# A change to a kernel

A Trainium2 kernel in Tile for eight cores. Each change is traced through the code before it is run; then its result is given, and at the end why.

## The inputs

From the reference program:

~~~python
kernel_name = 'mk_conv_seq_d2_conv_nchw1024_r2_ce673d'
~~~

The reference program's inputs, by name, type and shape, before any split over the cores:

~~~text
x: bfloat16 [32, 512, 14, 14]
L0_conv_w1: bfloat16 [128, 512, 1, 1]
L0_conv_b1: bfloat16 [128]
L0_conv_g1: bfloat16 [128]
L0_conv_be1: bfloat16 [128]
L0_conv_w2: bfloat16 [128, 128, 3, 3]
L0_conv_b2: bfloat16 [128]
L0_conv_g2: bfloat16 [128]
L0_conv_be2: bfloat16 [128]
L0_conv_w3: bfloat16 [512, 128, 1, 1]
L0_conv_b3: bfloat16 [512]
L0_conv_g3: bfloat16 [512]
L0_conv_be3: bfloat16 [512]
L0_conv_residual_scale: bfloat16 [1]
L1_conv_w1: bfloat16 [128, 512, 1, 1]
L1_conv_w2: bfloat16 [128, 128, 3, 3]
L1_conv_w3: bfloat16 [512, 128, 1, 1]
L1_conv_bias1b: bfloat16 [1]
L1_conv_bias2a: bfloat16 [1]
L1_conv_bias2b: bfloat16 [1]
L1_conv_bias3a: bfloat16 [1]
L1_conv_bias3b: bfloat16 [1]
L1_conv_rscale: bfloat16 [1]
L1_conv_rbias: bfloat16 [1]
~~~

## The kernel

This version passes the check below.

~~~python
from contextlib import ExitStack
import numpy as np
import concourse.bass as bass
import concourse.tile as tile
from concourse import mybir
from concourse.libnrt import (
    PhysicalAddress,
    get_dma_mask_from_physical,
    logical_to_physical_core_id,
)
BF = mybir.dt.bfloat16
F32 = mybir.dt.float32
ACTF = mybir.ActivationFunctionType
ALU = mybir.AluOpType
AX = mybir.AxisListType
ET = mybir.EngineType
N_CORES = 8
IMGS = 4
HW = 196
NJ = 4
NPIX = 32 * HW
EPS = 1e-5
def input_shard_spec():
    return {"x": (("core_a", "core_b", "hbm"), None, None, None)}
def kernel(tc, ins, outs):
    nc = tc.nc
    out = outs[0]
    x = ins["x"]
    GROUPS = [list(range(N_CORES))]
    const = np.zeros((128, 136), np.float32)
    const[:, :128] = np.eye(128)
    for r in range(16):
        if r % 2 == 0:
            const[r, 128] = 1.0 / NPIX
            const[r, 129] = -1.0 / NPIX
        else:
            const[r, 130] = 1.0 / NPIX
    const[16, 130] = 1.0
    for r in range(32):
        const[r, 131] = 1.0 / NPIX
        const[r, 132 + r % 4] = 1.0 / NPIX
    const[32, 132:136] = 1.0
    const_dram = nc.inline_tensor(const)
    with ExitStack() as ctx:
        sb = ctx.enter_context(tc.sbuf_pool(name="sb", bufs=1))
        ps = ctx.enter_context(tc.psum_pool(name="ps", bufs=1))
        def bank(i, name, shape=(128, 512), dt=F32):
            return ps.tile(list(shape), dt, tag=f"b{i}", bufs=1, name=name)
        xs = [sb.tile([128, NJ, HW], BF, name=f"x{n}") for n in range(IMGS)]
        w1n = [sb.tile([128, 512], BF, name=f"w1n{l}") for l in range(2)]
        w2n = [sb.tile([128, 1152], BF, name=f"w2n{l}") for l in range(2)]
        w3n = [sb.tile([128, 512], BF, name=f"w3n{l}") for l in range(2)]
        cst = sb.tile([128, 136], F32, name="cst")
        identb = sb.tile([128, 128], BF, name="identb")
        gb = sb.tile([128, 12], BF, name="gb")
        gf = sb.tile([128, 12], F32, name="gf")
        scal = sb.tile([1, 8], BF, name="scal")
        ones = sb.tile([1, 128], BF, name="ones")
        junk = sb.tile([128, 512], BF, name="junk")
        junkv = sb.tile([128, 512], BF, name="junkv")
        recv = [sb.tile([17, 128], F32, name=f"recv{k}") for k in range(2)]
        recvm = sb.tile([32, 128], F32, name="recvm")
        recvq = sb.tile([33, 128], F32, name="recvq")
        slots = sb.tile([128, 28, NJ * HW], BF, name="slots")
        def col(name):
            return ins[name].rearrange("(p o) -> p o", o=1)
        def load_x(eng, n):
            eng.dma_start(
                out=xs[n][:].rearrange("p j f -> p (j f)"),
                in_=x[n].rearrange("(p j) h w -> p (j h w)", p=128),
            )
        def load_w(eng, l, which):
            if which == 3:
                eng.dma_start(
                    out=w3n[l][:],
                    in_=ins[f"L{l}_conv_w3"].rearrange("(p j) i h w -> p (j i h w)", j=NJ),
                )
            else:
                t = (w1n if which == 1 else w2n)[l]
                eng.dma_start(
                    out=t[:], in_=ins[f"L{l}_conv_w{which}"].rearrange("o i h w -> o (i h w)")
                )
        for t in recv:
            nc.vector.memset(t[:], EPS)
        nc.vector.memset(recvq[:], EPS)
        nc.gpsimd.memset(identb[:], 1.0)
        nc.gpsimd.affine_select(
            out=identb[:], in_=identb[:], compare_op=ALU.is_equal, fill=0.0, base=0,
            pattern=[[-1, 128]], channel_multiplier=1,
        )
        load_w(nc.sync, 0, 1)
        load_x(nc.scalar, 0)
        load_x(nc.sync, 1)
        load_x(nc.scalar, 2)
        load_x(nc.sync, 3)
        nc.gpsimd.dma_start(out=cst[:], in_=const_dram[:, :])
        load_w(nc.sync, 0, 2)
        load_w(nc.sync, 0, 3)
        for c, nm in enumerate(["L0_conv_g1", "L0_conv_be1", "L0_conv_g2", "L0_conv_be2"]):
            nc.sync.dma_start(out=gb[:, c : c + 1], in_=col(nm))
        for c, nm in enumerate(["L0_conv_g3", "L0_conv_be3"]):
            nc.sync.dma_start(
                out=gb[:, 4 + 4 * c : 8 + 4 * c], in_=ins[nm].rearrange("(p j) -> p j", j=NJ)
            )
        SC = [
            "L0_conv_residual_scale",
            "L1_conv_bias1b",
            "L1_conv_bias2a",
            "L1_conv_bias2b",
            "L1_conv_bias3a",
            "L1_conv_bias3b",
            "L1_conv_rscale",
            "L1_conv_rbias",
        ]
        for c, nm in enumerate(SC):
            nc.sync.dma_start(out=scal[:, c : c + 1], in_=col(nm))
        a1p = [sb.tile([128, 16, 16], BF, name=f"a1p{n}") for n in range(IMGS)]
        c1p = [sb.tile([128, 16, 16], BF, name=f"c1p{n}") for n in range(IMGS)]
        w1t = [sb.tile([128, NJ, 128], BF, name=f"w1t{l}") for l in range(2)]
        w2t = [sb.tile([128, 9, 128], BF, name=f"w2t{l}") for l in range(2)]
        w3t = [sb.tile([128, NJ, 128], BF, name=f"w3t{l}") for l in range(2)]
        sc = sb.tile([128, 8], F32, name="sc")
        sp = sb.tile([128, 2], F32, name="sp")
        g3 = sb.tile([128, 8], F32, name="g3")
        lb = sb.tile([128, 4], F32, name="lb")
        qa = sb.tile([128, 4], F32, name="qa")
        qb = sb.tile([128, 4], F32, name="qb")
        tiny = sb.tile([128, 2], F32, name="tiny")
        w1v = [w1n[l][:].rearrange("o (p j) -> o j p", j=NJ) for l in range(2)]
        w2v = [w2n[l][:].rearrange("o (i t) -> o t i", t=9) for l in range(2)]
        w3v = [w3n[l][:].rearrange("p (j i) -> p j i", j=NJ) for l in range(2)]
        with tc.collective(
            replica_groups=GROUPS,
            shared_outs=[
                recv[0][0:16, :], recv[1][0:16, :], recvm[:], recvq[0:32, :], slots[:],
            ],
            sems=4 + IMGS,
        ) as cc, tc.manual_schedule(engines={ET.PE, ET.Activation, ET.DVE}):
            nc.vector.memset(junk[:], 0.0)
            nc.vector.memset(ones[:], 1.0)
            nc.vector.memset(qb[:], 0.0)
            nc.vector.memset(tiny[:], 1.0)
            for t in a1p + c1p:
                nc.gpsimd.memset(t[:], 0.0)
            nc.scalar.activation(tiny[:, 1:2], tiny[:, 0:1], ACTF.Exp)
            def warm(p, k):
                for _ in range(k):
                    nc.tensor.matmul(
                        p[:, :], lhsT=junk[:, :128], rhs=junk[:], start=True, stop=True
                    )
            def transp(b, views, dst, engs):
                pt = bank(b, f"tr{nc.next_id()}", (128, 8, 128), BF)
                for i, v in enumerate(views):
                    nc.tensor.transpose(pt[:, i, :], v, identb[:])
                nb = len(views)
                if engs == "v":
                    nc.vector.tensor_copy(dst, pt[:, :nb, :])
                else:
                    nc.scalar.copy(dst, pt[:, :nb, :])
            def exchange(k, rows_ps, rsb, dst, np_):
                nc.vector.tensor_copy(rsb[:], rows_ps)
                inc = cc.remote_dma_broadcast_einops(
                    dst, rsb[:], remote_sem=cc.sems[k], repeat="R p c -> S (R p) c"
                )
                return inc
            def bn_params(k, inc, gcol, bcol, red):
                cc.wait_inc(cc.sems[k], inc, acquire=[recv[k][0:16, :]])
                nc.tensor.matmul(
                    red[:, 0:3], lhsT=recv[k][:], rhs=cst[0:17, 128:131], start=True, stop=True
                )
                pr = sb.tile([128, 8], F32, name=f"pr{k}")
                v, nmg, r, s, b, l = (pr[:, i : i + 1] for i in range(6))
                nc.vector.tensor_scalar(
                    out=v, in0=red[:, 0:1], scalar1=red[:, 1:2], scalar2=red[:, 2:3],
                    op0=ALU.mult, op1=ALU.add,
                )
                nc.vector.tensor_tensor(out=nmg, in0=red[:, 1:2], in1=gcol, op=ALU.mult)
                nc.scalar.activation(l, v, ACTF.Ln)
                nc.scalar.activation(r, l, ACTF.Exp, scale=-0.5)
                nc.vector.tensor_tensor(out=s, in0=r, in1=gcol, op=ALU.mult)
                nc.vector.tensor_scalar(
                    out=b, in0=r, scalar1=nmg, scalar2=bcol, op0=ALU.mult, op1=ALU.add
                )
                return s, b
            def sq_sum(p, st, n):
                nc.vector.reduce_sum(out=st[:, 0, n : n + 1], in_=p[:, :HW], axis=AX.X)
                nc.scalar.activation(
                    junkv[:, :HW], p[:, :HW], ACTF.Square, accum_out=st[:, 1, n : n + 1]
                )
            def rows_of(rows, st):
                for n in range(IMGS):
                    nc.tensor.matmul(
                        rows[0:2, :128], lhsT=st[:, :, n], rhs=cst[:, :128],
                        start=n == 0, stop=n == IMGS - 1,
                    )
            y1 = [bank(n, f"y1_{n}") for n in range(IMGS)]
            warm(y1[3], 4)
            transp(6, [w1v[0][:, j, :] for j in (0, 1)], w1t[0][:, 0:2, :], "v")
            transp(5, [w1v[0][:, j, :] for j in (2, 3)], w1t[0][:, 2:4, :], "a")
            st1 = sb.tile([128, 2, IMGS], F32, name="st1")
            rows1 = bank(7, "rows1")
            for n in range(IMGS):
                for j in range(NJ):
                    nc.tensor.matmul(
                        y1[n][:, :HW], lhsT=w1t[0][:, j, :], rhs=xs[n][:, j, :],
                        start=j == 0, stop=j == NJ - 1,
                    )
                if n < IMGS - 1:
                    warm(y1[3], 1)
                sq_sum(y1[n], st1, n)
            tr = bank(6, "trw2a", (128, 8, 128), BF)
            tr2 = bank(5, "trw2b", (128, 8, 128), BF)
            for t in range(5):
                nc.tensor.transpose(tr[:, t, :], w2v[0][:, t, :], identb[:])
            rows_of(rows1, st1)
            rsb1 = sb.tile([2, 128], F32, name="rsb1")
            inc = exchange(0, rows1[0:2, :128], rsb1, recv[0][0:16, :], 2)
            for t in range(5, 9):
                nc.tensor.transpose(tr2[:, t - 5, :], w2v[0][:, t, :], identb[:])
            nc.scalar.copy(w2t[0][:, 0:5, :], tr[:, 0:5, :])
            nc.vector.tensor_copy(w2t[0][:, 5:9, :], tr2[:, 0:4, :])
            tr3 = bank(4, "trw3", (128, 8, 128), BF)
            for j in range(NJ):
                nc.tensor.transpose(tr3[:, j, :], w3v[0][:, j, :], identb[:])
            nc.vector.tensor_copy(gf[:], gb[:])
            nc.scalar.copy(w3t[0][:], tr3[:, 0:4, :])
            wb = bank(6, "warm1")
            warm(wb, 5)
            red1 = bank(7, "red1")
            s1, b1 = bn_params(0, inc, gf[:, 0:1], gf[:, 1:2], red1)
            for w in (1, 2, 3):
                t = {1: w1n, 2: w2n, 3: w3n}[w][1]
                nc.gpsimd.tensor_copy(t[0:1, 0:1], b1[0:1, :])
                load_w(nc.sync, 1, w)
            def norm_relu(eng, dst, src, s, b, tmp, accum=None):
                if eng == "a":
                    nc.scalar.activation(dst, src, ACTF.Relu, bias=b, scale=s, accum_out=accum)
                else:
                    nc.vector.tensor_scalar(
                        out=tmp, in0=src, scalar1=s, scalar2=b, op0=ALU.mult, op1=ALU.add
                    )
            def img(ap):
                return ap.rearrange("p (h w) -> p h w", h=14)
            for n in range(IMGS):
                src = y1[n][:, :HW]
                if n % 2 == 0:
                    nc.scalar.activation(
                        a1p[n][:, 1:15, 1:15], img(src), ACTF.Relu, bias=b1, scale=s1
                    )
                else:
                    tmp = sb.tile([128, HW], F32, name=f"t1_{n}")
                    nc.vector.tensor_scalar(
                        out=tmp[:], in0=src, scalar1=s1, scalar2=b1, op0=ALU.mult, op1=ALU.add
                    )
                    nc.vector.tensor_scalar(
                        out=a1p[n][:, 1:15, 1:15], in0=img(tmp[:]), scalar1=0.0, scalar2=None,
                        op0=ALU.max,
                    )
            st2 = sb.tile([128, 2, IMGS], F32, name="st2")
            y2 = [bank(b, f"y2_{n}") for n, b in enumerate((4, 5, 0, 1))]
            rows2 = bank(7, "rows2")
            for n in range(IMGS):
                for t in range(9):
                    dy, dx = divmod(t, 3)
                    nc.tensor.matmul(
                        y2[n][:, :HW], lhsT=w2t[0][:, t, :],
                        rhs=a1p[n][:, dy : dy + 14, dx : dx + 14],
                        start=t == 0, stop=t == 8,
                    )
                sq_sum(y2[n], st2, n)
                if n == 1:
                    scp = bank(6, "scp", (128, 8))
                    nc.tensor.matmul(scp[:], lhsT=ones[:], rhs=scal[:], start=True, stop=True)
                    nc.vector.tensor_copy(sc[:], scp[:])
            tr = bank(6, "trw1", (128, 8, 128), BF)
            for j in range(NJ):
                nc.tensor.transpose(tr[:, j, :], w1v[1][:, j, :], identb[:])
            rows_of(rows2, st2)
            rsb2 = sb.tile([2, 128], F32, name="rsb2")
            inc = exchange(1, rows2[0:2, :128], rsb2, recv[1][0:16, :], 2)
            nc.vector.tensor_copy(w1t[1][:], tr[:, 0:4, :])
            tr = bank(2, "trw2c", (128, 8, 128), BF)
            tr2 = bank(3, "trw2d", (128, 8, 128), BF)
            for t in range(5):
                nc.tensor.transpose(tr[:, t, :], w2v[1][:, t, :], identb[:])
            for t in range(5, 9):
                nc.tensor.transpose(tr2[:, t - 5, :], w2v[1][:, t, :], identb[:])
            nc.scalar.activation(sp[:, 0:1], sc[:, 0:1], ACTF.Abs)
            nc.scalar.activation(sp[:, 0:1], sp[:, 0:1], ACTF.Exp, scale=-1.0)
            nc.scalar.activation(sp[:, 0:1], sp[:, 0:1], ACTF.Ln, bias=1.0)
            nc.scalar.copy(w2t[1][:, 0:5, :], tr[:, 0:5, :])
            nc.vector.tensor_copy(w2t[1][:, 5:9, :], tr2[:, 0:4, :])
            nc.vector.tensor_scalar(
                out=sp[:, 1:2], in0=sc[:, 0:1], scalar1=0.0, scalar2=sp[:, 0:1],
                op0=ALU.max, op1=ALU.add,
            )
            nc.vector.tensor_scalar(
                out=g3[:], in0=gf[:, 4:12], scalar1=sp[:, 1:2], scalar2=None, op0=ALU.mult
            )
            wb = bank(6, "warm2")
            warm(wb, 5)
            red2 = bank(7, "red2")
            s2, b2 = bn_params(1, inc, gf[:, 2:3], gf[:, 3:4], red2)
            xb = [sb.tile([128, 2, HW], F32, name=f"xb{n}") for n in range(IMGS)]
            for n in range(IMGS):
                for j in range(2):
                    nc.gpsimd.tensor_scalar(
                        out=xb[n][:, j, :], in0=xs[n][:, j, :], scalar1=g3[:, 4 + j : 5 + j],
                        scalar2=None, op0=ALU.add,
                    )
            a2 = sb.tile([128, IMGS, HW], BF, name="a2")
            asum = sb.tile([128, IMGS], F32, name="asum")
            zer = sb.tile([128, HW], BF, name="zer")
            nc.gpsimd.memset(zer[:], 0.0)
            def act2(n, eng):
                src = y2[n][:, :HW]
                if eng == "a":
                    nc.scalar.activation(
                        a2[:, n, :], src, ACTF.Relu, bias=b2, scale=s2,
                        accum_out=asum[:, n : n + 1],
                    )
                else:
                    tmp = sb.tile([128, HW], F32, name=f"t2_{n}")
                    nc.vector.tensor_scalar(
                        out=tmp[:], in0=src, scalar1=s2, scalar2=b2, op0=ALU.mult, op1=ALU.add
                    )
                    nc.vector.scalar_tensor_tensor(
                        out=a2[:, n, :], in0=tmp[:], scalar=0.0, in1=zer[:], op0=ALU.max,
                        op1=ALU.add, accum_out=asum[:, n : n + 1],
                    )
            act2(2, "a")
            act2(3, "v")
            act2(0, "a")
            act2(1, "v")
            y3b = {(1, 0): 2, (1, 1): 3, (1, 2): 6, (1, 3): 0, (0, 0): 1, (0, 1): 4, (0, 2): 5, (0, 3): 0}
            bn = sb.tile([128, 2, 4, 3], F32, name="bn")
            rowm = bank(7, "rowm")
            rsm = sb.tile([4, 128], F32, name="rsm")
            for c in (1, 0):
                for j in (0, 2, 1, 3):
                    p = bank(y3b[c, j], f"y3_{c}_{j}")
                    nc.tensor.matmul(
                        p[:, : 2 * HW], lhsT=w3t[0][:, j, :], rhs=a2[:, 2 * c : 2 * c + 2, :],
                        start=True, stop=True,
                    )
                    if j < 2:
                        nc.vector.bn_stats(out=bn[:, j, 2 * c : 2 * c + 2, :], in_=p[:, : 2 * HW])
                    else:
                        dst = qa if c == 1 else qb
                        nc.scalar.activation(
                            junkv[:, : 2 * HW], p[:, : 2 * HW], ACTF.Square,
                            accum_out=dst[:, j : j + 1],
                        )
                if c == 1:
                    nc.tensor.matmul(
                        rowm[0:4, :128], lhsT=asum[:], rhs=cst[:, :128], start=True, stop=True
                    )
                    incm = exchange(2, rowm[0:4, :128], rsm, recvm[:], 4)
            nc.vector.scalar_tensor_tensor(
                out=bn[:, :, :, 0], in0=bn[:, :, :, 1], scalar=float(HW), in1=bn[:, :, :, 1],
                op0=ALU.mult, op1=ALU.mult,
            )
            nc.vector.tensor_reduce(
                out=qa[:, 0:2], in_=bn[:, :, :, 0::2], axis=AX.XY, op=ALU.add
            )
            rowq = bank(7, "rowq")
            nc.tensor.matmul(rowq[0:4, :128], lhsT=qa[:], rhs=cst[:, :128], start=True, stop=False)
            nc.tensor.matmul(rowq[0:4, :128], lhsT=qb[:], rhs=cst[:, :128], start=False, stop=True)
            rsq = sb.tile([4, 128], F32, name="rsq")
            incq = exchange(3, rowq[0:4, :128], rsq, recvq[0:32, :], 4)
            cc.wait_inc(cc.sems[2], incm, acquire=[recvm[:]])
            ma = bank(2, "ma")
            nc.tensor.matmul(ma[:, 0:1], lhsT=recvm[:], rhs=cst[0:32, 131:132], start=True, stop=True)
            mf = sb.tile([128, 4], F32, name="mf")
            mh = sb.tile([128, 3], BF, name="mh")
            nc.vector.tensor_copy(mf[:, 0:1], ma[:, 0:1])
            nc.vector.tensor_copy(mh[:, 0:1], mf[:, 0:1])
            a2c = sb.tile([128, IMGS, HW], BF, name="a2c")
            nc.vector.tensor_scalar(
                out=a2c[:, 0, :], in0=a2[:, 0, :], scalar1=mf[:, 0:1], scalar2=None, op0=ALU.subtract
            )
            nc.vector.tensor_tensor(out=mf[:, 1:2], in0=mf[:, 0:1], in1=mh[:, 0:1], op=ALU.subtract)
            nc.vector.tensor_copy(mh[:, 1:2], mf[:, 1:2])
            nc.vector.tensor_tensor(out=mf[:, 2:3], in0=mf[:, 1:2], in1=mh[:, 1:2], op=ALU.subtract)
            nc.vector.tensor_copy(mh[:, 2:3], mf[:, 2:3])
            SET = [(0, 3, 6, 7), (1, 4, 5, 2)]
            y3c = {}
            def Y(n):
                for h in range(2):
                    p = bank(SET[n % 2][h], f"y3c_{n}_{h}")
                    y3c[n, h] = p
                    for jj in range(2):
                        nc.tensor.matmul(
                            p[:, jj * HW : (jj + 1) * HW], lhsT=w3t[0][:, 2 * h + jj, :],
                            rhs=a2c[:, n, :], start=True, stop=True,
                        )
            Y(0)
            m3p = bank(2, "m3p")
            for j in range(NJ):
                nc.tensor.matmul(
                    m3p[:, 3 * j : 3 * j + 3], lhsT=w3t[0][:, j, :], rhs=mh[:], start=True, stop=True
                )
            nm3 = sb.tile([128, NJ], F32, name="nm3")
            msq = sb.tile([128, NJ], F32, name="msq")
            nc.vector.tensor_reduce(
                out=nm3[:], in_=m3p[:, 0:12].rearrange("p (j k) -> p j k", k=3), axis=AX.X, op=ALU.add
            )
            nc.vector.tensor_tensor(out=msq[:], in0=nm3[:], in1=nm3[:], op=ALU.mult)
            nc.vector.tensor_scalar(
                out=a2c[:, 1:4, :], in0=a2[:, 1:4, :], scalar1=mf[:, 0:1], scalar2=None,
                op0=ALU.subtract,
            )
            tr = bank(5, "trw3b", (128, 8, 128), BF)
            for j in range(NJ):
                nc.tensor.transpose(tr[:, j, :], w3v[1][:, j, :], identb[:])
            nc.scalar.copy(w3t[1][:], tr[:, 0:4, :])
            nc.gpsimd.tensor_tensor(out=lb[:, 0:1], in0=sc[:, 1:2], in1=sc[:, 2:3], op=ALU.add)
            nc.gpsimd.tensor_tensor(out=lb[:, 1:2], in0=sc[:, 3:4], in1=sc[:, 4:5], op=ALU.add)
            nc.gpsimd.tensor_tensor(out=lb[:, 2:3], in0=sc[:, 5:6], in1=sc[:, 6:7], op=ALU.mult)
            nc.gpsimd.tensor_tensor(out=lb[:, 2:3], in0=lb[:, 2:3], in1=sc[:, 7:8], op=ALU.add)
            wb = bank(4, "warm3")
            warm(wb, 4)
            cc.wait_inc(cc.sems[3], incq, acquire=[recvq[0:32, :]])
            red3 = bank(7, "red3")
            nc.tensor.matmul(
                red3[:, 0:4], lhsT=recvq[:], rhs=cst[0:33, 132:136], start=True, stop=True
            )
            v3 = sb.tile([128, NJ], F32, name="v3")
            l3 = sb.tile([128, NJ], F32, name="l3")
            r3 = sb.tile([128, NJ], F32, name="r3")
            s3 = sb.tile([128, NJ], F32, name="s3")
            nc.vector.tensor_tensor(out=v3[:], in0=red3[:, 0:4], in1=msq[:], op=ALU.subtract)
            nc.scalar.activation(l3[:], v3[:], ACTF.Ln)
            nc.scalar.activation(r3[:], l3[:], ACTF.Exp, scale=-0.5)
            nc.vector.tensor_tensor(out=s3[:], in0=r3[:], in1=g3[:, 0:4], op=ALU.mult)
            x1 = [sb.tile([128, NJ, HW], BF, name=f"x1_{n}") for n in range(IMGS)]
            c2 = [sb.tile([128, HW], BF, name=f"c2_{n}") for n in range(IMGS)]
            os_ = [sb.tile([128, NJ, HW], BF, name=f"o{n}") for n in range(IMGS)]
            c1b, c2b, c3b = {}, {}, {}
            def X(n):
                t01 = sb.tile([128, 2, HW], F32, tag="t01", bufs=2, name=f"t01_{n}")
                t23 = sb.tile([128, 2, HW], BF, tag="t23", bufs=2, name=f"t23_{n}")
                u23 = sb.tile([128, 2, HW], BF, tag="u23", bufs=2, name=f"u23_{n}")
                for jj in range(2):
                    v = slice(jj * HW, (jj + 1) * HW)
                    nc.vector.scalar_tensor_tensor(
                        out=t01[:, jj, :], in0=y3c[n, 0][:, v], scalar=s3[:, jj : jj + 1],
                        in1=xb[n][:, jj, :], op0=ALU.mult, op1=ALU.add,
                    )
                    nc.scalar.activation(
                        t23[:, jj, :], y3c[n, 1][:, v], ACTF.Identity,
                        bias=g3[:, 6 + jj : 7 + jj], scale=s3[:, 2 + jj : 3 + jj],
                    )
                nc.scalar.activation(x1[n][:, 0:2, :], t01[:], ACTF.Relu)
                nc.vector.tensor_tensor(out=u23[:], in0=t23[:], in1=xs[n][:, 2:4, :], op=ALU.add)
                nc.vector.tensor_scalar(
                    out=x1[n][:, 2:4, :], in0=u23[:], scalar1=0.0, scalar2=None, op0=ALU.max
                )
            def C1(n):
                p = bank(SET[n % 2][0], f"c1_{n}")
                c1b[n] = p
                for j in range(NJ):
                    nc.tensor.matmul(
                        p[:, :HW], lhsT=w1t[1][:, j, :], rhs=x1[n][:, j, :],
                        start=j == 0, stop=j == NJ - 1,
                    )
            def EV1(n):
                nc.scalar.activation(
                    c1p[n][:, 1:15, 1:15], img(c1b[n][:, :HW]), ACTF.Identity, bias=lb[:, 0:1]
                )
            def ID(n):
                for h in range(2):
                    p = bank(SET[n % 2][2 + h], f"c3_{n}_{h}")
                    c3b[n, h] = p
                    nc.tensor.matmul(
                        p[:, : 2 * HW], lhsT=identb[:], rhs=x1[n][:, 2 * h : 2 * h + 2, :],
                        start=True, stop=False,
                    )
            def C2(n):
                p = bank(SET[n % 2][1], f"c2b_{n}")
                c2b[n] = p
                for t in range(9):
                    dy, dx = divmod(t, 3)
                    nc.tensor.matmul(
                        p[:, :HW], lhsT=w2t[1][:, t, :], rhs=c1p[n][:, dy : dy + 14, dx : dx + 14],
                        start=t == 0, stop=t == 8,
                    )
            def EV2(n):
                nc.vector.tensor_scalar(
                    out=c2[n][:], in0=c2b[n][:, :HW], scalar1=lb[:, 1:2], scalar2=sc[:, 6:7],
                    op0=ALU.add, op1=ALU.mult,
                )
            def C3(n):
                for h in range(2):
                    for jj in range(2):
                        nc.tensor.matmul(
                            c3b[n, h][:, jj * HW : (jj + 1) * HW], lhsT=w3t[1][:, 2 * h + jj, :],
                            rhs=c2[n][:], start=False, stop=jj == 1,
                        )
            def OUT(n):
                nc.scalar.activation(
                    os_[n][:, 0:2, :], c3b[n, 0][:, : 2 * HW].rearrange("p (j f) -> p j f", j=2),
                    ACTF.Relu, bias=lb[:, 2:3],
                )
                nc.vector.tensor_scalar(
                    out=os_[n][:, 2:4, :],
                    in0=c3b[n, 1][:, : 2 * HW].rearrange("p (j f) -> p j f", j=2),
                    scalar1=lb[:, 2:3], scalar2=0.0, op0=ALU.add, op1=ALU.max,
                )
            X(0); C1(0); Y(1); ID(0); EV1(0); X(1); C2(0); C1(1); ID(1); EV2(0); C3(0); OUT(0)
            EV1(1); Y(2); C2(1); X(2); EV2(1); C1(2); ID(2); C3(1); OUT(1)
            EV1(2); Y(3); C2(2); X(3); EV2(2); C1(3); ID(3); C3(2); OUT(2)
            EV1(3); C2(3); EV2(3); C3(3); OUT(3)
            def rank_pa(arm, r):
                base = arm.logical - arm.logical % N_CORES
                phys = logical_to_physical_core_id(base + r, arm.node_id_4, trn_type="TRN2")
                return phys, PhysicalAddress.from_phys(phys, node_id=arm.node_id_4)
            for arm in tc.SwitchCoreId([ET.Pool]):
                me = arm.logical % N_CORES
                p0, pa0 = rank_pa(arm, 0)
                if me == 0:
                    tot = sum(
                        get_dma_mask_from_physical(rank_pa(arm, r)[0], p0).bit_count()
                        for r in range(1, N_CORES)
                    )
                    for n in range(IMGS):
                        cc.wait_inc(
                            cc.sems[4 + n], tot, acquire=[slots[:, 7 * n : 7 * n + 7, :]]
                        )
                else:
                    mask = get_dma_mask_from_physical(arm.pa.phys, p0)
                    for n in range(IMGS):
                        cc.remote_dma(
                            slots[:, 7 * n + me - 1, :],
                            os_[n][:].rearrange("p j f -> p (j f)"),
                            remote_sem=cc.sems[4 + n],
                            pid=pa0.pnc,
                            routing_id=pa0.rid,
                            dma_engine_mask=mask,
                        )
            pid = nc.sync.partition_id()
            with tc.If(pid == 0):
                for n in range(IMGS):
                    nc.sync.dma_start(
                        out=out[n].rearrange("(p j) h w -> p (j h w)", p=128),
                        in_=os_[n][:].rearrange("p j f -> p (j f)"),
                    )
                for n in range(IMGS):
                    for r in range(1, N_CORES):
                        nc.sync.dma_start(
                            out=out[4 * r + n].rearrange("(p j) h w -> p (j h w)", p=128),
                            in_=slots[:, 7 * n + r - 1, :],
                        )
~~~

## The check

Each version is built for the chip and then run in the instruction-level simulator with its race detector on. The run must end, and the outputs must be finite and agree with the reference within bounds. A version can fail by a data race, a semaphore race, a deadlock, NaN or inf, wrong values, a read of memory that it has not written, or a refusal by the build. The simulator fills memory that was never written with NaN and refuses most reads of bytes that still belong to an earlier tile. Tile gives a tile its slot at its first write; tiles of one tag take their slots in the order in which the code first writes them, while other ready work may be reordered; a deadlock over slots is found when the kernel is built.

## Change 1, to the kernel above

~~~diff
--- before.py
+++ after.py
@@ -47,15 +47,17 @@
         def bank(i, name, shape=(128, 512), dt=F32):
             return ps.tile(list(shape), dt, tag=f"b{i}", bufs=1, name=name)
         xs = [sb.tile([128, NJ, HW], BF, name=f"x{n}") for n in range(IMGS)]
-        w1n = [sb.tile([128, 512], BF, name=f"w1n{l}") for l in range(2)]
-        w2n = [sb.tile([128, 1152], BF, name=f"w2n{l}") for l in range(2)]
-        w3n = [sb.tile([128, 512], BF, name=f"w3n{l}") for l in range(2)]
+        wl1 = sb.tile([128, 2176], BF, name="wl1")
+        w1n = [sb.tile([128, 512], BF, name="w1n0")[:], wl1[:, 0:512]]
+        w2n = [sb.tile([128, 1152], BF, name="w2n0")[:], wl1[:, 512:1664]]
+        w3n = [sb.tile([128, 512], BF, name="w3n0")[:], wl1[:, 1664:2176]]
         cst = sb.tile([128, 136], F32, name="cst")
         identb = sb.tile([128, 128], BF, name="identb")
         gb = sb.tile([128, 12], BF, name="gb")
         gf = sb.tile([128, 12], F32, name="gf")
         scal = sb.tile([1, 8], BF, name="scal")
         ones = sb.tile([1, 128], BF, name="ones")
+        rsc = sb.tile([1, 1], BF, name="rsc")
         junk = sb.tile([128, 512], BF, name="junk")
         junkv = sb.tile([128, 512], BF, name="junkv")
         recv = [sb.tile([17, 128], F32, name=f"recv{k}") for k in range(2)]
@@ -72,13 +74,13 @@
         def load_w(eng, l, which):
             if which == 3:
                 eng.dma_start(
-                    out=w3n[l][:],
+                    out=w3n[l],
                     in_=ins[f"L{l}_conv_w3"].rearrange("(p j) i h w -> p (j i h w)", j=NJ),
                 )
             else:
                 t = (w1n if which == 1 else w2n)[l]
                 eng.dma_start(
-                    out=t[:], in_=ins[f"L{l}_conv_w{which}"].rearrange("o i h w -> o (i h w)")
+                    out=t, in_=ins[f"L{l}_conv_w{which}"].rearrange("o i h w -> o (i h w)")
                 )
         for t in recv:
             nc.vector.memset(t[:], EPS)
@@ -90,6 +92,7 @@
         )
         load_w(nc.sync, 0, 1)
         load_x(nc.scalar, 0)
+        nc.sync.dma_start(out=rsc[:], in_=col("L0_conv_residual_scale"))
         load_x(nc.sync, 1)
         load_x(nc.scalar, 2)
         load_x(nc.sync, 3)
@@ -103,7 +106,6 @@
                 out=gb[:, 4 + 4 * c : 8 + 4 * c], in_=ins[nm].rearrange("(p j) -> p j", j=NJ)
             )
         SC = [
-            "L0_conv_residual_scale",
             "L1_conv_bias1b",
             "L1_conv_bias2a",
             "L1_conv_bias2b",
@@ -113,7 +115,7 @@
             "L1_conv_rbias",
         ]
         for c, nm in enumerate(SC):
-            nc.sync.dma_start(out=scal[:, c : c + 1], in_=col(nm))
+            nc.sync.dma_start(out=scal[:, c + 1 : c + 2], in_=col(nm))
         a1p = [sb.tile([128, 16, 16], BF, name=f"a1p{n}") for n in range(IMGS)]
         c1p = [sb.tile([128, 16, 16], BF, name=f"c1p{n}") for n in range(IMGS)]
         w1t = [sb.tile([128, NJ, 128], BF, name=f"w1t{l}") for l in range(2)]
@@ -126,23 +128,25 @@
         qa = sb.tile([128, 4], F32, name="qa")
         qb = sb.tile([128, 4], F32, name="qb")
         tiny = sb.tile([128, 2], F32, name="tiny")
-        w1v = [w1n[l][:].rearrange("o (p j) -> o j p", j=NJ) for l in range(2)]
-        w2v = [w2n[l][:].rearrange("o (i t) -> o t i", t=9) for l in range(2)]
-        w3v = [w3n[l][:].rearrange("p (j i) -> p j i", j=NJ) for l in range(2)]
+        w1v = [w1n[l].rearrange("o (p j) -> o j p", j=NJ) for l in range(2)]
+        w2v = [w2n[l].rearrange("o (i t) -> o t i", t=9) for l in range(2)]
+        w3v = [w3n[l].rearrange("p (j i) -> p j i", j=NJ) for l in range(2)]
         with tc.collective(
             replica_groups=GROUPS,
             shared_outs=[
                 recv[0][0:16, :], recv[1][0:16, :], recvm[:], recvq[0:32, :], slots[:],
             ],
             sems=4 + IMGS,
-        ) as cc, tc.manual_schedule(engines={ET.PE, ET.Activation, ET.DVE}):
+        ) as cc, tc.manual_schedule(engines={ET.PE, ET.Activation, ET.DVE, ET.Pool}):
             nc.vector.memset(junk[:], 0.0)
+            zer = sb.tile([128, HW], BF, name="zer")
+            nc.gpsimd.memset(zer[:], 0.0)
             nc.vector.memset(ones[:], 1.0)
             nc.vector.memset(qb[:], 0.0)
             nc.vector.memset(tiny[:], 1.0)
             for t in a1p + c1p:
                 nc.gpsimd.memset(t[:], 0.0)
-            nc.scalar.activation(tiny[:, 1:2], tiny[:, 0:1], ACTF.Exp)
+            nc.scalar.preload_act_table_set("natural_log_exp_and_others")
             def warm(p, k):
                 for _ in range(k):
                     nc.tensor.matmul(
@@ -197,6 +201,16 @@
             warm(y1[3], 4)
             transp(6, [w1v[0][:, j, :] for j in (0, 1)], w1t[0][:, 0:2, :], "v")
             transp(5, [w1v[0][:, j, :] for j in (2, 3)], w1t[0][:, 2:4, :], "a")
+            rsp = bank(7, "rsp", (128, 1))
+            nc.tensor.matmul(rsp[:], lhsT=ones[:], rhs=rsc[:], start=True, stop=True)
+            nc.scalar.activation(sp[:, 0:1], rsp[:], ACTF.Abs)
+            nc.vector.tensor_copy(sp[:, 1:2], rsp[:])
+            nc.scalar.activation(sp[:, 0:1], sp[:, 0:1], ACTF.Exp, scale=-1.0)
+            nc.scalar.activation(sp[:, 0:1], sp[:, 0:1], ACTF.Ln, bias=1.0)
+            nc.vector.tensor_scalar(
+                out=sp[:, 1:2], in0=sp[:, 1:2], scalar1=0.0, scalar2=sp[:, 0:1],
+                op0=ALU.max, op1=ALU.add,
+            )
             st1 = sb.tile([128, 2, IMGS], F32, name="st1")
             rows1 = bank(7, "rows1")
             for n in range(IMGS):
@@ -223,14 +237,25 @@
             for j in range(NJ):
                 nc.tensor.transpose(tr3[:, j, :], w3v[0][:, j, :], identb[:])
             nc.vector.tensor_copy(gf[:], gb[:])
+            nc.vector.tensor_scalar(
+                out=g3[:], in0=gf[:, 4:12], scalar1=sp[:, 1:2], scalar2=None, op0=ALU.mult
+            )
+            xb = [sb.tile([128, 2, HW], F32, name=f"xb{n}") for n in range(IMGS)]
+            def fold(n):
+                for j in range(2):
+                    nc.gpsimd.tensor_scalar(
+                        out=xb[n][:, j, :], in0=xs[n][:, j, :], scalar1=g3[:, 4 + j : 5 + j],
+                        scalar2=None, op0=ALU.add,
+                    )
+            fold(0)
+            fold(1)
             nc.scalar.copy(w3t[0][:], tr3[:, 0:4, :])
             wb = bank(6, "warm1")
-            warm(wb, 5)
+            warm(wb, 3)
             red1 = bank(7, "red1")
             s1, b1 = bn_params(0, inc, gf[:, 0:1], gf[:, 1:2], red1)
+            nc.vector.tensor_copy(wl1[0:1, 0:1665:832], s1[0:1, :].to_broadcast([1, 3]))
             for w in (1, 2, 3):
-                t = {1: w1n, 2: w2n, 3: w3n}[w][1]
-                nc.gpsimd.tensor_copy(t[0:1, 0:1], b1[0:1, :])
                 load_w(nc.sync, 1, w)
             def norm_relu(eng, dst, src, s, b, tmp, accum=None):
                 if eng == "a":
@@ -272,12 +297,21 @@
                     scp = bank(6, "scp", (128, 8))
                     nc.tensor.matmul(scp[:], lhsT=ones[:], rhs=scal[:], start=True, stop=True)
                     nc.vector.tensor_copy(sc[:], scp[:])
+                    for o, a, b, op in ((0, 1, 2, ALU.add), (1, 3, 4, ALU.add), (2, 5, 6, ALU.mult)):
+                        nc.gpsimd.tensor_tensor(
+                            out=lb[:, o : o + 1], in0=sc[:, a : a + 1], in1=sc[:, b : b + 1], op=op
+                        )
+                    nc.gpsimd.tensor_tensor(
+                        out=lb[:, 2:3], in0=lb[:, 2:3], in1=sc[:, 7:8], op=ALU.add
+                    )
             tr = bank(6, "trw1", (128, 8, 128), BF)
             for j in range(NJ):
                 nc.tensor.transpose(tr[:, j, :], w1v[1][:, j, :], identb[:])
             rows_of(rows2, st2)
             rsb2 = sb.tile([2, 128], F32, name="rsb2")
             inc = exchange(1, rows2[0:2, :128], rsb2, recv[1][0:16, :], 2)
+            fold(2)
+            fold(3)
             nc.vector.tensor_copy(w1t[1][:], tr[:, 0:4, :])
             tr = bank(2, "trw2c", (128, 8, 128), BF)
             tr2 = bank(3, "trw2d", (128, 8, 128), BF)
@@ -285,33 +319,14 @@
                 nc.tensor.transpose(tr[:, t, :], w2v[1][:, t, :], identb[:])
             for t in range(5, 9):
                 nc.tensor.transpose(tr2[:, t - 5, :], w2v[1][:, t, :], identb[:])
-            nc.scalar.activation(sp[:, 0:1], sc[:, 0:1], ACTF.Abs)
-            nc.scalar.activation(sp[:, 0:1], sp[:, 0:1], ACTF.Exp, scale=-1.0)
-            nc.scalar.activation(sp[:, 0:1], sp[:, 0:1], ACTF.Ln, bias=1.0)
             nc.scalar.copy(w2t[1][:, 0:5, :], tr[:, 0:5, :])
             nc.vector.tensor_copy(w2t[1][:, 5:9, :], tr2[:, 0:4, :])
-            nc.vector.tensor_scalar(
-                out=sp[:, 1:2], in0=sc[:, 0:1], scalar1=0.0, scalar2=sp[:, 0:1],
-                op0=ALU.max, op1=ALU.add,
-            )
-            nc.vector.tensor_scalar(
-                out=g3[:], in0=gf[:, 4:12], scalar1=sp[:, 1:2], scalar2=None, op0=ALU.mult
-            )
             wb = bank(6, "warm2")
-            warm(wb, 5)
+            warm(wb, 3)
             red2 = bank(7, "red2")
             s2, b2 = bn_params(1, inc, gf[:, 2:3], gf[:, 3:4], red2)
-            xb = [sb.tile([128, 2, HW], F32, name=f"xb{n}") for n in range(IMGS)]
-            for n in range(IMGS):
-                for j in range(2):
-                    nc.gpsimd.tensor_scalar(
-                        out=xb[n][:, j, :], in0=xs[n][:, j, :], scalar1=g3[:, 4 + j : 5 + j],
-                        scalar2=None, op0=ALU.add,
-                    )
             a2 = sb.tile([128, IMGS, HW], BF, name="a2")
             asum = sb.tile([128, IMGS], F32, name="asum")
-            zer = sb.tile([128, HW], BF, name="zer")
-            nc.gpsimd.memset(zer[:], 0.0)
             def act2(n, eng):
                 src = y2[n][:, :HW]
                 if eng == "a":
@@ -363,26 +378,25 @@
             nc.vector.tensor_reduce(
                 out=qa[:, 0:2], in_=bn[:, :, :, 0::2], axis=AX.XY, op=ALU.add
             )
+            cc.wait_inc(cc.sems[2], incm, acquire=[recvm[:]])
+            ma = bank(2, "ma")
+            nc.tensor.matmul(ma[:, 0:1], lhsT=recvm[:], rhs=cst[0:32, 131:132], start=True, stop=True)
             rowq = bank(7, "rowq")
             nc.tensor.matmul(rowq[0:4, :128], lhsT=qa[:], rhs=cst[:, :128], start=True, stop=False)
             nc.tensor.matmul(rowq[0:4, :128], lhsT=qb[:], rhs=cst[:, :128], start=False, stop=True)
+            mf = sb.tile([128, 2], F32, name="mf")
+            mh = sb.tile([128, 3], BF, name="mh")
+            nc.vector.tensor_copy(mh[:, 0:1], ma[:, 0:1])
+            nc.vector.tensor_copy(mf[:, 0:1], ma[:, 0:1])
             rsq = sb.tile([4, 128], F32, name="rsq")
             incq = exchange(3, rowq[0:4, :128], rsq, recvq[0:32, :], 4)
-            cc.wait_inc(cc.sems[2], incm, acquire=[recvm[:]])
-            ma = bank(2, "ma")
-            nc.tensor.matmul(ma[:, 0:1], lhsT=recvm[:], rhs=cst[0:32, 131:132], start=True, stop=True)
-            mf = sb.tile([128, 4], F32, name="mf")
-            mh = sb.tile([128, 3], BF, name="mh")
-            nc.vector.tensor_copy(mf[:, 0:1], ma[:, 0:1])
-            nc.vector.tensor_copy(mh[:, 0:1], mf[:, 0:1])
+            nc.vector.tensor_tensor(out=mh[:, 1:2], in0=mf[:, 0:1], in1=mh[:, 0:1], op=ALU.subtract)
+            nc.vector.tensor_tensor(out=mf[:, 1:2], in0=mf[:, 0:1], in1=mh[:, 0:1], op=ALU.subtract)
+            nc.vector.tensor_tensor(out=mh[:, 2:3], in0=mf[:, 1:2], in1=mh[:, 1:2], op=ALU.subtract)
             a2c = sb.tile([128, IMGS, HW], BF, name="a2c")
             nc.vector.tensor_scalar(
                 out=a2c[:, 0, :], in0=a2[:, 0, :], scalar1=mf[:, 0:1], scalar2=None, op0=ALU.subtract
             )
-            nc.vector.tensor_tensor(out=mf[:, 1:2], in0=mf[:, 0:1], in1=mh[:, 0:1], op=ALU.subtract)
-            nc.vector.tensor_copy(mh[:, 1:2], mf[:, 1:2])
-            nc.vector.tensor_tensor(out=mf[:, 2:3], in0=mf[:, 1:2], in1=mh[:, 1:2], op=ALU.subtract)
-            nc.vector.tensor_copy(mh[:, 2:3], mf[:, 2:3])
             SET = [(0, 3, 6, 7), (1, 4, 5, 2)]
             y3c = {}
             def Y(n):
@@ -414,12 +428,8 @@
             for j in range(NJ):
                 nc.tensor.transpose(tr[:, j, :], w3v[1][:, j, :], identb[:])
             nc.scalar.copy(w3t[1][:], tr[:, 0:4, :])
-            nc.gpsimd.tensor_tensor(out=lb[:, 0:1], in0=sc[:, 1:2], in1=sc[:, 2:3], op=ALU.add)
-            nc.gpsimd.tensor_tensor(out=lb[:, 1:2], in0=sc[:, 3:4], in1=sc[:, 4:5], op=ALU.add)
-            nc.gpsimd.tensor_tensor(out=lb[:, 2:3], in0=sc[:, 5:6], in1=sc[:, 6:7], op=ALU.mult)
-            nc.gpsimd.tensor_tensor(out=lb[:, 2:3], in0=lb[:, 2:3], in1=sc[:, 7:8], op=ALU.add)
             wb = bank(4, "warm3")
-            warm(wb, 4)
+            warm(wb, 2)
             cc.wait_inc(cc.sems[3], incq, acquire=[recvq[0:32, :]])
             red3 = bank(7, "red3")
             nc.tensor.matmul(
@@ -545,7 +555,6 @@
                         out=out[n].rearrange("(p j) h w -> p (j h w)", p=128),
                         in_=os_[n][:].rearrange("p j f -> p (j f)"),
                     )
-                for n in range(IMGS):
                     for r in range(1, N_CORES):
                         nc.sync.dma_start(
                             out=out[4 * r + n].rearrange("(p j) h w -> p (j h w)", p=128),
~~~

### Trace

**Step 1, inventory.**
- Layer 1 weights: `w1n[1]`, `w2n[1]`, `w3n[1]` become slices 0:512, 512:1664 and 1664:2176 of one tile `wl1`. The lists now hold APs.
- New `rsc` [1,1] BF. `load_w` and the views drop `[:]`.
- New DMA into `rsc` on sync. `SC` loses its first name. The `scal` DMAs write column `c + 1`.
- Pool joins `manual_schedule`. `zer` moves to the front. The Exp becomes `preload_act_table_set`.
- `rsp` in bank 7 feeds `sp[:, 0:1]` and `sp[:, 1:2]` early.
- `g3`, `xb` and `fold(0)`, `fold(1)` move before `warm1`; `fold(2)`, `fold(3)` move after exchange 1. The warm counts shrink.
- The three Pool gate copies into the layer 1 weights become one DVE copy of `s1` into `wl1[0:1, 0:1665:832]`.
- The `lb` operations move to the `n == 1` trip. The old softplus block goes.
- The wait on `sems[2]`, with `ma` (bank 2), moves before `rowq` and exchange 3. `mf` is [128,2], and the split of the mean is rewritten.
- The output DMAs are interleaved per image.

**Step 2, weight slices.** The widths are 512 + 1152 + 512 = 2176, which is the tile width. Slice 512:1664 has 1152 = 128·9 elements, as `"o (i t) -> o t i"` with t=9 needs. Slice 1664:2176 has 512 = 4·128. Every use of the lists (`out=w3n[l]`, `out=t`, `w1n[l].rearrange`) takes an AP. The removed lines `t[0:1, 0:1]` were the only other use.

**Step 3, gate copy.** Indices 0:1665:832 give 0, 832 and 1664. Element 0 lies in the first slice, 832 in the second and 1664 in the third. Each DMA from `load_w(nc.sync, 1, w)` overwrites one of them, so each is a write after a write of the same tile, and Tile orders it after the copy. The source is `s1[0:1, :]` broadcast to [1,3], written by `out=s`. The DMAs cover their slices in full, so the transposes read only loaded weights.

**Step 4, rsp and sp.** `ones` is memset earlier on DVE and `rsc` is filled by its DMA, so both operands of the [128,1] matmul have a writer. Bank 7 had no earlier user, and `rows1` in the same tag is written after the Abs and the `tensor_copy` that read `rsp`. ScalarE and DVE both read bank 7; Tile serialises same-bank pairs within a tensor. The Trainium skill on PSUM says that two reads of one bank × quadrant collide as well, so that ordering matters here, and it is present. The values: Abs, Exp(-|x|), Ln(1+·), then max(x,0) plus that, with x in `sp[:, 1:2]`. This is the same softplus, and the in-place DVE operation reads and writes the same column element for element.

**Step 5, scal.** The question is whether every column of `scal` still has a writer. `scal = sb.tile([1, 8], ...)` has columns 0..7. After the removal `SC` has seven names: bias1b, bias2a, bias2b, bias3a, bias3b, rscale, rbias. The loop writes `scal[:, c + 1 : c + 2]`:
- c=0 writes column 1.
- c=3 writes column 4.
- c=6 writes column 7.

Column 0 was written by the entry `"L0_conv_residual_scale"`, which now goes to `rsc` instead. No memset of `scal` appears before the loop or after it: the memsets name `recv`, `recvq`, `identb`, `junk`, `zer`, `ones`, `qb`, `tiny`, `a1p` and `c1p`.

The reader is unchanged: `nc.tensor.matmul(scp[:], lhsT=ones[:], rhs=scal[:], start=True, stop=True)`, issued in the `n == 1` trip. `rhs=scal[:]` covers all 8 columns, so the moving operand includes the 2 bytes of column 0 in partition 0, which hold the simulator's NaN fill. With K=1, output column 0 would be 1.0·NaN on 128 partitions if the read went through, and `nc.vector.tensor_copy(sc[:], scp[:])` would carry it into `sc[:, 0:1]`.

Are the bytes shared with something written? Pool `sb` has bufs=1 and `scal` has its own name and tag, so `scal` has its own slot. No line writes that column.

**Step 6, does the NaN reach an output.** Later reads of `sc` are columns 1..7: (1,2), (3,4), (5,6) and 7 in the `lb` operations, and 6:7 in `EV2`. `sc[:, 0:1]` was read only by the removed softplus block. The final values would not contain it. The read of unwritten bytes still happens at the matmul, on every core and every schedule.

**Step 7, Pool order.** `fold(0)` needs `g3`, which needs `gf` and `sp`, both issued on DVE before `bn_params(0)`. Pool therefore waits on nothing that depends on a later Pool instruction. The `lb` operations need `sc`, written by DVE just before them. How the broadcast and `wait_inc` are placed on engines is not printed; in program order each send precedes its own wait.

**Step 8, lb.** The tuples (0,1,2,add), (1,3,4,add), (2,5,6,mult), then add column 7, equal the removed lines. Pool operands are all SBUF. The last add reads the mult's column on the same partitions, so each core reads what it wrote itself.

**Step 9, ma before rowq.** `sems[2]` is raised by exchange 2, sent inside the c==1 pass on every core, so waiting before exchange 3 makes no cycle. Bank 2 last held `y3_1_0`, read by `bn_stats`, and `ma` follows it in tag order. `m3p` comes after both reads of `ma`. `rowq` in bank 7 follows `rowm`, which exchange 2 copied out.

**Step 10, mean split.** mh0 = bf16(m), mh1 = bf16(m−mh0), mf1 = m−mh0 in fp32, mh2 = bf16(mf1−mh1). The old sequence gave the same three terms. `mf` uses columns 0 and 1 only, which fit [128,2].

**Step 11, the rest.** `zer` is written before `act2` reads it. `xb` is complete before `X`. The interleaved output loops keep the same source and destination indices, for example n=3, r=7 reads slot 27 of 28. `preload_act_table_set` has no printed definition, so nothing is concluded from it.

**Step 12, weighing.** One fault is certain: column 0 of `scal` has no writer and `rhs=scal[:]` reads it midway through the second convolution. It can be reported as a read of never-written memory; the cause is the unwritten read. The forecast is a failure at the `scp` matmul.

Verdict before the run: it reads memory that it has not written, or goes out of bounds (chance of passing: 4 in 100).

### Result

The version read memory that it had not written, or went out of bounds.

~~~text
concourse.bass_interp.WorkerFailure: Worker process crashed during simulation: 1 (exit code 1), 2 (exit code 1), 3 (exit code 1), 4 (exit code 1), 5 (exit code 1), 6 (exit code 1), 7 (exit code 1), 8 (exit code 1)
Worker 1 raised RuntimeError: Attempt to read data for sbuf tensor scal_113 (id: 18) accessed memory that's partially uninitialized
(The other workers' errors are in this exception's `raised`, and on stderr.)
~~~

## Trying a fix

Step 5 found this fault. The message's `scal_113` (id 18) is the tile `scal`; "partially uninitialized" is its column 0, read by `rhs=scal[:]` on workers 1 to 8. Since `rsc` carries that scale, the matmul and its copy need only columns 1 to 7.

~~~diff
--- before.py
+++ after.py
@@ -296,6 +296,8 @@
                 if n == 1:
                     scp = bank(6, "scp", (128, 8))
-                    nc.tensor.matmul(scp[:], lhsT=ones[:], rhs=scal[:], start=True, stop=True)
-                    nc.vector.tensor_copy(sc[:], scp[:])
+                    nc.tensor.matmul(
+                        scp[:, 1:8], lhsT=ones[:], rhs=scal[:, 1:8], start=True, stop=True
+                    )
+                    nc.vector.tensor_copy(sc[:, 1:8], scp[:, 1:8])
                     for o, a, b, op in ((0, 1, 2, ALU.add), (1, 3, 4, ALU.add), (2, 5, 6, ALU.mult)):
                         nc.gpsimd.tensor_tensor(
~~~

The seven DMAs write exactly columns 1 to 7, and the patched matmul and copy touch only those. Later readers of `sc` use columns 1 to 7, so nothing reads its unwritten column 0. No tile, count or bank changes. The risk left is a second fault hidden behind the crash, such as one in the Pool order, the earlier `ma`, or the rewritten mean split; steps 7, 9 and 10 found none, so a pass is likely. Chance of passing: 87 in 100.

The patched version passed the check.

The run confirms that column 0 was the only fault that the check met. The patched version was not run on a chip. The patch cures the fault: the unwritten bytes are no longer read. It gives up no overlap and no part of the change. A memset of `scal` ahead of its DMAs would also do.

## Why change 1 failed

The deciding rule, that memory must be written before it is read, is the check's own. Before the change, `SC` had eight names written at index `c`, so its DMAs filled the whole tile that the matmul reads.

On a chip this fault should do no harm (not run): by the code, stale bytes would reach only column 0 of `scp` and `sc`, and the later reads take columns 1 to 7.

The trace in hindsight. The forecast was right. Step 5 decided it, and its recount holds. Step 6 also holds, and the patched version relies on it: no remaining line reads `sc[:, 0:1]`. Step 7 left the placement of `wait_inc` open. The settled rule closes that: by default it executes nothing and holds no engine, and users of the acquired buffers wait. Step 11 concluded nothing about `preload_act_table_set`; the patched version keeps that line and passed, so the build and simulator accept it.

To carry over. When a value moves out of a packed tile into its own load, list the columns still written and compare them with the columns that each reader of the tile covers.
